# A change to a kernel

A Trainium2 kernel in raw Bass. Each change is traced through the code before it is run; then its result is given, and at the end why.

## The inputs

From the reference program:

~~~python
kernel_name = 'mk_early_fusion_d1_tok_img768_r4_fdeb7d'
~~~

The reference program's inputs, by name, type and shape:

~~~text
x: float32 [64, 1, 224, 224]
txt: float32 [64, 32, 192]
L0_tok_proj_w: float32 [96, 1, 16, 16]
L0_tok_proj_b: float32 [96]
L0_tok_off_w: float32 [512, 1, 16, 16]
L0_tok_off_b: float32 [512]
L0_tok_mod_w: float32 [256, 1, 16, 16]
L0_tok_mod_b: float32 [256]
L0_tok_reg_w: float32 [96, 1, 16, 16]
L0_attn_qkv_w: float32 [576, 192]
L0_attn_qkv_b: float32 [576]
L0_attn_grassman_scale: float32 []
L0_attn_conv_w: float32 [12, 24]
L0_attn_conv_b: float32 [12]
L0_attn_proj_w: float32 [192, 192]
L0_attn_proj_b: float32 [192]
L0_ffn_W1: float32 [768, 192]
L0_ffn_b1: float32 [768]
L0_ffn_W2: float32 [192, 768]
L0_ffn_b2: float32 [192]
L0_ffn_s_gelu: float32 []
L0_ffn_s_out: float32 []
~~~

## The kernel

This version passes the check below. Parts that the changes do not touch are left out, as marked.

~~~python
from contextlib import ExitStack
import concourse.bass as bass
from concourse import mybir
F32 = mybir.dt.float32
BF16 = mybir.dt.bfloat16
ALU = mybir.AluOpType
ACT = mybir.ActivationFunctionType
AX_X = mybir.AxisListType.X
B = 64
IMG = 224
PATCH = 16
GRID = IMG // PATCH
NP = GRID * GRID
NT = 32
N = NP + NT
D = 192
HALF = D // 2
K = PATCH * PATCH
H = 12
HD = D // H
HG = H // 2
C = HG * HD
FF = 768
EPS = 1e-5
T0, T1 = 128, N - 128
PAIRS = B * GRID * GRID // 2 // 128
WIN_R, WIN_C = PATCH + 2, 2 * PATCH + 2
CONV = 3 * K + HALF
NS = 10
NCH = -(-N // NS)
ROWS1 = 64
ONE_ROW = ROWS1 + NS * HG
EXW = NCH * NS * HG + 4
MAGIC = 12582912.0
def view(base, *dims):
    return bass.AP(base.tensor, base.offset, [list(base.ap[0]), *[list(d) for d in dims]])
class Tally:
    def __init__(self, base):
        self.value = base
    def next(self):
        self.value = self.value + 1
        return 1
def in_pairs(eng, steps, body):
    body(0, 0)
    body(0, 1)
    with eng.Fori(1, steps // 2) as i:
        body(i, 0)
        body(i, 1)
    if steps % 2:
        body(steps // 2, 0)
def pipelined(eng, steps, front, back):
    def two_steps(i):
        front(i, 1)
        back(i, 0)
        front(i + 1, 0)
        back(i, 1)
# ... lines 57 to 67 left out
def tokenize(nc, io, tokens, far):
    with ExitStack() as ctx:
        def sb(name, shape, dt=F32):
            return ctx.enter_context(nc.sbuf_tensor("a_" + name, shape, dt))
        def ps(name, shape):
            return ctx.enter_context(nc.psum_tensor("a_" + name, shape, F32))
        def sem(name):
            return ctx.enter_context(nc.semaphore(name))
        def two(make, name, *a):
            return [make(f"{name}{b}", *a) for b in range(2)]
# ... lines 78 to 113 left out
        def _(sp):
# ... lines 115 to 119 left out
            def load(i, b):
                g = 2 * i + b
                sp.wait_ge(conv_done[b][1], i)
                sp.dma_start(patch_t[b][:], io["patches_t"][g]).then_inc(patch_in[b], 16)
                sp.wait_ge(sampled_done[b], i)
                sp.dma_start(window[b][:], io["windows"][g]).then_inc(window_in[b], 16)
                if not (isinstance(i, int) and i == 0):
                    store(g - 2, b, i)
            def store(g, b, done):
                sp.wait_ge(token_done[b], done)
                sp.dma_start(tokens[g], token[b][:]).then_inc(stored[b], 16)
# ... lines 131 to 136 left out
        def _(pool):
            nc.gpsimd.memset(ones3[:], 1.0).then_inc(setup, 1)
# ... lines 139 to 144 left out
            def convolve(i, b):
                g = 2 * i + b
                pe.wait_ge(patch_in[b], 16 * (i + 1))
                for u in range(2):
                    pe.wait_ge(conv_read[u], g)
                    for out, lo, hi in ((off_ps[u], 0, 2 * K), (mod_ps[u], 2 * K, CONV)):
                        nc.tensor.matmul(out[:, 0:hi - lo], ones3[:], bias3[:, lo:hi], start=True, stop=False)
                        for c in range(2):
                            last = nc.tensor.matmul(out[:, 0:hi - lo], patch_t[b][:, c, u, :], conv_w[:, c, lo:hi],
                                                    start=False, stop=c == 1)
                    last.then_inc(conv_done[b][u], 1)
# ... lines 156 to 180 left out
                    def to(kind):
                        return view(hat[b][:, kind, 0, PATCH * u:], [2 * K, 2], [2 * PATCH, PATCH], [1, PATCH])
# ... lines 183 to 197 left out
            def copy_out(i, b):
                act.wait_ge(turned[b], i + 1)
                act.wait_ge(def_done[b], i)
                nc.scalar.activation(sampled_t[b][:], turn_ps[b][:], ACT.Copy).then_inc(turned_out[b], 1)
                act.wait_ge(def_done[b], i + 1)
                nc.scalar.activation(token[b][:, :, HALF:D],
                                     def_ps[b][:, 0:D].rearrange("p (u h) -> p u h", u=2),
                                     ACT.Copy).then_inc(token_done[b], 1)
# ... lines 206 to 226 left out
                def pixels(dx):
                    return view(window[b][:, 1 + dx:], [WIN_C, 3], [WIN_C, PATCH], [1, 2 * PATCH])
                def across(kind):
                    return view(hat[b][:, kind, 1, :], [0, 3], [2 * PATCH, PATCH], [1, 2 * PATCH])
                def rows(tile):
                    return tile[:].rearrange("p f (y x) -> p f y x", y=PATCH)
# ... lines 233 to 257 left out
def resample(nc, io, tokens, far):
    W = IMG + 2
    with ExitStack() as ctx:
        def sb(name, shape, dt=F32):
            return ctx.enter_context(nc.sbuf_tensor("r_" + name, shape, dt))
        def ps(name, shape):
            return ctx.enter_context(nc.psum_tensor("r_" + name, shape, F32))
        def sem(name):
            return ctx.enter_context(nc.semaphore("r_" + name))
        def two(make, name, *a):
            return [make(f"{name}{b}", *a) for b in range(2)]
# ... lines 269 to 369 left out
        def _(act):
            act.wait_ge(flag_done, 4)
            with act.If(act.value_load(flag[0:1, 0:1]) != 0):
                with act.Fori(0, PAIRS) as g:
                    for u in range(2):
                        act.wait_ge(conv_done, 2 * g + u + 1)
                        nc.scalar.activation(mask[:], mod_ps[:, 0:K], ACT.Sigmoid).then_inc(mask_done, 1)
                        nc.scalar.activation(token[:, u, 0:HALF], mod_ps[:, K:K + HALF], ACT.Copy).then_inc(token_done, 1)
                        act.wait_ge(turned, 2 * g + u + 1)
                        nc.scalar.activation(sampled_t[:], turn_ps[:, :, 0:128], ACT.Copy).then_inc(turned_out, 1)
                        act.wait_ge(def_done, 2 * g + u + 1)
                        nc.scalar.activation(token[:, u, HALF:D], def_ps[:, 0:HALF], ACT.Copy).then_inc(token_done, 1)
# ... lines 382 to 397 left out
                        def chained(ins):
                            ins.then_inc(step_done, step.next())
                            dve.wait_ge(step_done, step.value)
# ... lines 401 to 429 left out
def qkv(nc, io, tokens, scratch):
    img = tokens.rearrange("g p (u d) -> (g p u) d", u=2).rearrange("(b n) d -> b n d", n=NP)
    with ExitStack() as ctx:
        def sb(name, shape, dt=F32):
            return ctx.enter_context(nc.sbuf_tensor("b_" + name, shape, dt))
        def ps(name, shape):
            return ctx.enter_context(nc.psum_tensor("b_" + name, shape, F32))
        def sem(name):
            return ctx.enter_context(nc.semaphore("b_" + name))
        def two(make, name, *a):
            return [make(f"{name}{b}", *a) for b in range(2)]
# ... lines 441 to 471 left out
        def _(sp):
            sp.dma_start(w[:], io["qkv_w"]).then_inc(w_in, 16)
            sp.dma_start(ident[:], io["ident"]).then_inc(w_in, 16)
            def load(i, b):
                g = 2 * i + b
                sp.wait_ge(normed_done[b], i)
                sp.dma_start(h[b][:, 0, :], img[g, 0:T0]).then_inc(h_in[b], 16)
                sp.dma_start(h[b][0:NP - T0, 1, :], img[g, T0:NP]).then_inc(h_in[b], 16)
                sp.dma_start(h[b][NP - T0:T1, 1, :], io["txt"][g]).then_inc(h_in[b], 16)
            in_pairs(sp, B, load)
# ... lines 482 to 487 left out
            def store(i, b):
                g = 2 * i + b
                for t in range(2):
                    pool.wait_ge(qk_out[t], g + 1)
                pool.dma_start(scratch["top"][g], qk[b][0:HD, 0, :]).then_inc(top_stored[b], 16)
                pool.wait_ge(v_out[b], 2 * (i + 1))
                pool.dma_start(scratch["v"][g, 0:T0], v[b][:, 0]).then_inc(v_stored[b], 16)
                pool.dma_start(scratch["v"][g, T0:N], v[b][0:T1, 1]).then_inc(v_stored[b], 16)
                pool.wait_ge(gram_out[b], i + 1)
                pool.dma_start(scratch["gram"][g], gram[b][:]).then_inc(gram_stored[b], 16)
                pool.wait_ge(qk_t_out[b], i + 1)
                pool.dma_start(scratch["qk_t"][g], qk_t[b][:]).then_inc(qk_t_stored[b], 16)
# ... lines 500 to 565 left out
            def back(i, b):
                act.wait_ge(qk_used[b], i + 1)
                act.wait_ge(qk_t_stored[b], 16 * i)
                nc.scalar.activation(qk_t[b][:].rearrange("p (a c) n -> p a (c n)", a=2), turn_ps[0:C, :, 0:2 * N],
                                     ACT.Copy).then_inc(qk_t_out[b], 1)
# ... lines 571 to 603 left out
            def back(i, b):
                g = 2 * i + b
                dve.wait_ge(gram_done, g + 1)
                dve.wait_ge(gram_stored[b], 16 * i)
                nc.vector.tensor_copy(gram[b][:], gram_ps[0:C, 0:4 * C].rearrange("p (r c) -> p r c", r=4))\
                  .then_inc(gram_out[b], 1)
            pipelined(dve, B, front, back)
def scratch_tensors(nc):
    def dram(name, shape):
        return nc.dram_tensor("s_" + name, shape, F32, kind="Internal").ap()
    return {
        "top": dram("top", (B, HD, 2 * D)),
        "v": dram("v", (B, N, D)),
        "gram": dram("gram", (B, C, 4, C)),
        "qk_t": dram("qk_t", (B, C, 4, N)),
        "rinv": dram("rinv", (2, B, 2, C, HD)),
        "h2": dram("h2", (B * N, D)),
    }
def factor(nc, scratch):
    with ExitStack() as ctx:
        def sb(name, shape):
            return ctx.enter_context(nc.sbuf_tensor("c_" + name, shape, F32))
        def sem(name):
            return ctx.enter_context(nc.semaphore("c_" + name))
        S = HD * HD
# ... lines 629 to 643 left out
        def at(tile, row, column, rows, columns, by_row=HD, by_column=1):
            return view(tile[:, 0, HD * row + column:], [S, H], [by_row, rows], [by_column, columns])
        @block.sync
        def _(sp):
            for t in range(2):
                part = slice(B * t, B * t + B)
                sp.dma_start(top[part], scratch["top"][:, :, D * t:D * t + D]).then_inc(loaded, 16)
                for h in range(H):
                    f = HD * (h % HG)
                    sp.dma_start(gram[part, h, :].rearrange("b (i d) -> b i d", i=HD),
                                 scratch["gram"][:, f:f + HD, 2 * t + h // HG, f:f + HD]).then_inc(loaded, 16)
            sp.wait_ge(inv_done, 1)
            sp.dma_start(scratch["rinv"].rearrange("t b f c d -> (t b) (f c d)"),
                         out[:].rearrange("p h s -> p (h s)")).then_inc(stored, 16)
            sp.wait_ge(stored, 16)
        @block.gpsimd
        def _(pool):
            nc.gpsimd.memset(low[:], 0.0).then_inc(zeroed, 1)
            nc.gpsimd.memset(low_inv[:], 0.0).then_inc(zeroed, 1)
            pool.wait_ge(zeroed, 2)
            for tile in (low, low_inv):
                nc.gpsimd.memset(view(tile[:, 0, 0:], [S, H], [HD + 1, HD]), 1.0).then_inc(zeroed, 1)
        @block.scalar
        def _(act):
            act.wait_ge(diag_done, 1)
            nc.scalar.activation(root[:], view(gram[:, 0, 0:], [S, H], [HD + 1, HD]), ACT.Sqrt).then_inc(root_done, 1)
# ... lines 670 to 672 left out
            def chained(ins):
                ins.then_inc(step_done, step.next())
                dve.wait_ge(step_done, step.value)
# ... lines 676 to 723 left out
NPAIR = (NCH + 1) // 2
SPLIT = 5
HEAD_AT = 6
def attention_walk(eng, head, dots, mix, norm, turn, weigh, project):
    def pairs(before, at, after, lo, hi):
        def stage(step, p):
            if p < 0:
                if before:
                    step(*before, p + NPAIR)
            elif p < NPAIR:
                step(*at, p)
            elif after:
                step(*after, p - NPAIR)
        for p in range(lo, hi):
# ... lines 738 to 741 left out
            stage(turn, p - 2)
            if p in (HEAD_AT, HEAD_AT + 1) and after:
                head(*after, p - HEAD_AT)
            if p == 3 and before:
                weigh(*before)
            if p == 4 and before:
                project(*before)
    head(0, 0, 0)
# ... lines 750 to 753 left out
    def two_images(i):
        pairs(None, (i, 0), (i, 1), SPLIT, NPAIR)
        pairs((i, 0), (i, 1), None, 0, SPLIT)
        pairs(None, (i, 1), (i + 1, 0), SPLIT, NPAIR)
        pairs((i, 1), (i + 1, 0), None, 0, SPLIT)
# ... lines 759 to 770 left out
def attend(nc, io, tokens, scratch):
    img = tokens.rearrange("g p (u d) -> (g p u) d", u=2).rearrange("(b n) d -> b n d", n=NP)
    h2 = scratch["h2"].rearrange("(b n) d -> b n d", n=N)
    ROWS = NS * H
    NPAD = NCH * NS
    with ExitStack() as ctx:
        def sb(name, shape, dt=F32):
            return ctx.enter_context(nc.sbuf_tensor("d_" + name, shape, dt))
        def ps(name, shape):
            return ctx.enter_context(nc.psum_tensor("d_" + name, shape, F32))
        def sem(name):
            return ctx.enter_context(nc.semaphore("d_" + name))
        def two(make, name, *a):
            return [make(f"{name}{b}", *a) for b in range(2)]
# ... lines 785 to 825 left out
        def upto(g, p):
            value = g * NPAIR + p + 1
            return max(value, 0) if isinstance(value, int) else value
        def in_pair(p):
            return min(2, NCH - 2 * p)
        @block.sync
        def _(sp):
# ... lines 833 to 835 left out
            def load(i, b):
# ... lines 837 to 840 left out
                for t in range(2):
                    sp.dma_start(rinv[b][:, 2 * t:2 * t + 2, :], scratch["rinv"][t, g].rearrange("f c d -> c f d"))\
                      .then_inc(rinv_in[b], 16)
                if isinstance(i, int) and i == 0:
                    sp.wait_ge(setup, 2)
                sp.wait_ge(v32_done[b], i)
                sp.dma_start(v[b][:, 0], scratch["v"][g, 0:T0]).then_inc(v_in[b], 16)
                sp.dma_start(v[b][0:T1, 1], scratch["v"][g, T0:N]).then_inc(v_in[b], 16)
                sp.wait_ge(res_done[b], i)
                if not (isinstance(i, int) and i == 0):
                    store(g - 2, b)
                sp.dma_start(h[b][:, 0, :], img[g, 0:T0]).then_inc(h_in[b], 16)
                sp.dma_start(h[b][0:NP - T0, 1, :], img[g, T0:NP]).then_inc(h_in[b], 16)
                sp.dma_start(h[b][NP - T0:T1, 1, :], io["txt"][g]).then_inc(h_in[b], 16)
            def store(g, b):
                sp.dma_start(h2[g, 0:T0], res[b][:, 0, :]).then_inc(stored[b], 16)
                sp.dma_start(h2[g, T0:N], res[b][0:T1, 1, :]).then_inc(stored[b], 16)
# ... lines 858 to 879 left out
            def head(i, b, part):
                if part == 1:
                    return
                pool.wait_ge(rinv_in[b], 32 * (i + 1))
                pool.wait_ge(on_done[1 - b], i + b)
                nc.gpsimd.tensor_tensor(rinv_block[:], view(rinv[b][:, 0, :], [HD, 4], [0, HG], [1, HD]),
                                        view(head_of[:], [0, 4], [1, HG], [0, HD]), ALU.mult).then_inc(blocks_done[b], 1)
                pool.wait_ge(v_in[b], 32 * (i + 1))
                pool.wait_ge(weighed[b], i)
                pool.sem_inc(fence)
                nc.gpsimd.tensor_copy(view(v32[b][:, 0, 0, :], [4 * HD, H], [3 * HD, 2], [1, HD]),
                                      view(v[b][:, 0, :], [2 * HD, H], [HD, 2], [1, HD])).then_inc(v32_done[b], 1)
            def nothing(*_):
                pass
# ... lines 894 to 926 left out
            def mix(i, b, p):
                g = 2 * i + b
                pe.wait_ge(squared, upto(g, p))
                pe.wait_ge(exp_done, upto(g, p - 2))
                for c in range(in_pair(p)):
                    last = nc.tensor.matmul(mix_ps[p % 2][0:ROWS, N * c:N * c + N], mix_w[0:ONE_ROW + 1, :, :],
                                            square[p % 2][0:ONE_ROW + 1, c, :], start=True, stop=True)
                last.then_inc(mixed, 1)
            def turn(i, b, p):
                g = 2 * i + b
                pe.wait_ge(normed, upto(g, p))
                pe.wait_ge(turned_out, upto(g, p - 2))
                for c in range(in_pair(p)):
                    for t in range(2):
                        at = ROWS * (2 * t + c)
                        last = nc.tensor.transpose(turn_ps[p % 2][:, at:at + ROWS],
                                                   prob[p % 3][:, c, 128 * t:128 * t + 128], ident[0:ROWS, 0:ROWS])
                last.then_inc(turned, 1)
            def weigh(i, b):
                g = 2 * i + b
                pe.wait_ge(turned_out, upto(g, NPAIR - 1))
                pe.wait_ge(v32_done[b], i + 1)
                for x in range(H):
                    pair = x // 2
                    rows, c = 2 * HD * (pair % 3), pair // 3
                    for t, keys in tiles:
                        last = nc.tensor.matmul(out_ps[rows:rows + 2 * HD, N * c:N * c + N], v32[b][0:keys, t, x, :],
                                                prob_t[b][0:keys, t, x, 0:N], start=(x % 2, t) == (0, 0),
                                                stop=(x % 2, t) == (1, 1))
                last.then_inc(weighed[b], 1)
            def project(i, b):
                g = 2 * i + b
                pe.wait_ge(o_t_done, g + 1)
                for n, rows in tiles:
                    for c in range(2):
                        last = nc.tensor.matmul(out_ps[0:rows, D * n:D * n + D], o_t[0:C + 1 - c, c, T0 * n:T0 * n + rows],
                                                out_w[0:C + 1 - c, c, :], start=c == 0, stop=c == 1)
                last.then_inc(projected, 1)
            def nothing(*_):
                pass
# ... lines 967 to 970 left out
            def head(i, b, part):
                if part == 1:
                    return
                act.wait_ge(on_done[b], i + 1)
                nc.scalar.activation(k_on[b][:], k_ps[0:C, 0:2 * N].rearrange("p (c n) -> p c n", c=2),
                                     ACT.Copy).then_inc(k_on_done, 1)
            def dots(i, b, p):
                g = 2 * i + b
                act.wait_ge(dots_done, upto(g, p))
                act.wait_ge(mixed, upto(g, p - 2))
                n = in_pair(p)
                nc.scalar.activation(square[p % 2][0:ONE_ROW, 0:n, :],
                                     dots_ps[p % 2][0:ONE_ROW, 0:n * N].rearrange("p (c n) -> p c n", c=n),
                                     ACT.Square).then_inc(squared, 1)
            def mix(i, b, p):
                g = 2 * i + b
                act.wait_ge(lows_done, upto(g, p))
                act.wait_ge(turned, upto(g, p - 3))
                act.wait_ge(normed, upto(g, p - 2))
                for c in range(in_pair(p)):
                    last = nc.scalar.activation(prob[p % 3][:, c, 0:N], mix_ps[p % 2][0:ROWS, N * c:N * c + N], ACT.Exp,
                                                scale=-1.0, bias=low[p % 2][:, c:c + 1],
                                                accum_out=total[p % 2][:, c:c + 1])
                last.then_inc(exp_done, 1)
            def weigh(i, b):
                g = 2 * i + b
                act.wait_ge(weighed[b], i + 1)
                act.wait_ge(projected, g)
                nc.scalar.activation(o_t[0:C], out_ps[0:C, 0:2 * N].rearrange("p (c n) -> p c n", c=2),
                                     ACT.Copy).then_inc(o_t_done, 1)
            def nothing(*_):
                pass
            attention_walk(act, head, dots, mix, nothing, nothing, weigh, nothing)
        @block.vector
        def _(dve):
            dve.wait_ge(setup, 12)
            dve.wait_ge(const_in, 96)
            nc.vector.tensor_tensor(mix_sum[:], mix_raw[:, 0, :], mix_raw[:, 1, :], ALU.add).then_inc(mix_ready, 1)
            dve.wait_ge(mix_ready, 1)
            nc.vector.tensor_scalar(mix_sum[:], mix_sum[:], mix_scale[:], -1.0, ALU.mult, ALU.mult).then_inc(mix_ready, 1)
            dve.wait_ge(mix_ready, 2)
            nc.vector.tensor_tensor(mix_w[:], view(mix_sum[:], [1, H], [0, NS]), view(mix_here[:], [0, H], [1, NS]),
                                    ALU.mult).then_inc(mix_ready, 1)
            def head(i, b, half):
                dve.wait_ge(on_done[b], i + 1)
                nc.vector.tensor_tensor(view(spread[b][:, half, :], [HG, N], [1, HG]),
                                        view(q_ps[0:C, N * half:N * half + 1], [1, N], [0, HG]),
                                        view(head_of[:], [0, N], [1, HG]), ALU.mult).then_inc(spread_done, 1)
            def mix(i, b, p):
                g = 2 * i + b
                n = in_pair(p)
                dve.wait_ge(mixed, upto(g, p))
                dve.wait_ge(exp_done, upto(g, p - 2))
                nc.vector.tensor_reduce(low[p % 2][:, 0:n], mix_ps[p % 2][0:ROWS, 0:n * N].rearrange(
                    "p (c n) -> p c n", c=n), AX_X, ALU.min).then_inc(lows_done, 1)
            def norm(i, b, p):
                g = 2 * i + b
                n = in_pair(p)
                dve.wait_ge(exp_done, upto(g, p))
                nc.vector.reciprocal(inv[p % 2][:, 0:n], total[p % 2][:, 0:n]).then_inc(inv_done, 1)
                dve.wait_ge(inv_done, upto(g, p))
                for c in range(n):
                    last = nc.vector.tensor_scalar(prob[p % 3][:, c, 0:N], prob[p % 3][:, c, 0:N],
                                                   inv[p % 2][:, c:c + 1], None, ALU.mult)
                last.then_inc(normed, 1)
            def turn(i, b, p):
                g = 2 * i + b
                n = in_pair(p)
                dve.wait_ge(turned, upto(g, p))
                dve.wait_ge(weighed[b], i)
                for t in range(2):
                    last = nc.vector.tensor_copy(view(prob_t[b][:, t, 0, 2 * NS * p:], [NS, n], [NPAD, H], [1, NS]),
                                                 view(turn_ps[p % 2][:, 2 * ROWS * t:], [ROWS, n], [NS, H], [1, NS]))
                last.then_inc(turned_out, 1)
            def project(i, b):
                g = 2 * i + b
                dve.wait_ge(projected, g + 1)
                dve.wait_ge(h_in[b], 48 * (i + 1))
                dve.wait_ge(stored[b], 32 * i)
                for n, rows in tiles:
                    last = nc.vector.tensor_tensor(res[b][0:rows, n, :], out_ps[0:rows, D * n:D * n + D], h[b][0:rows, n, :],
                                                   ALU.add)
                last.then_inc(res_done[b], 1)
            def nothing(*_):
                pass
            attention_walk(dve, head, nothing, mix, norm, turn, nothing, project)
GROUP = 3
STEPS = B * N // (128 * GROUP)
def ffn(nc, io, scratch, out):
    T, FC = 128 * GROUP, FF // 128
    src = scratch["h2"].rearrange("(g p t) d -> g p t d", p=128, t=GROUP)
    dst = out.rearrange("b n d -> (b n) d").rearrange("(g p t) d -> g p t d", p=128, t=GROUP)
    with ExitStack() as ctx:
        def sb(name, shape, dt=F32):
            return ctx.enter_context(nc.sbuf_tensor("e_" + name, shape, dt))
        def ps(name, shape):
            return ctx.enter_context(nc.psum_tensor("e_" + name, shape, F32))
        def sem(name):
            return ctx.enter_context(nc.semaphore("e_" + name))
        def two(make, name, *a):
            return [make(f"{name}{b}", *a) for b in range(2)]
        ident = sb("ident", [128, 128])
        w1 = sb("w1", [C, 2, FF])
        w2 = sb("w2", [128, FC, D])
        w1q = sb("w1q", [C, 2, FF], BF16)
        w2q = sb("w2q", [128, FC, D], BF16)
        b1 = sb("b1", [128, FC])
        b2 = sb("b2", [128, D])
        s_gelu = sb("s_gelu", [128, 1])
        s_out = sb("s_out", [128, 1])
        eps = sb("eps", [128, 1])
        peak = sb("peak", [128, 4])
        peaks = sb("peaks", [128, 4])
        w_scale = sb("w_scale", [128, 2])
        w_inv = sb("w_inv", [128, 2])
        inv_gelu, inv_out, y_scale = sb("inv_gelu", [128, 1]), sb("inv_out", [128, 1]), sb("y_scale", [128, 1])
        h = two(sb, "h", [128, GROUP, D])
        h_again = two(sb, "h_again", [128, GROUP, D])
        bn_out = sb("stats", [128, 2 * GROUP, 6])
        moments = sb("moments", [128, 2 * GROUP, 2])
        std = sb("std", [128, 2 * GROUP])
        rstd = sb("rstd", [128, 2 * GROUP])
        normed = two(sb, "normed", [128, GROUP, D])
        rest = sb("rest", [C, 2, T])
        part = two(sb, "part", [C, 3, 2, T], BF16)
        act = [sb(f"act{k}", [128, T]) for k in range(3)]
        hidden = two(sb, "hidden", [128, FC, T], BF16)
        y = sb("y", [128, GROUP, D])
        res = two(sb, "res", [128, GROUP, D])
        norm_ps = ps("norm_ps", [128, 2, 512])
        hid_ps = [ps(f"hid_ps{k}", [128, 512]) for k in range(3)]
        y_ps = [ps(f"y_ps{t}", [128, 512]) for t in range(GROUP)]
        const_in, setup, w_step, w_peak, w_done = (sem(n) for n in ("const_in", "setup", "w_step", "w_peak", "w_done"))
        h_in, h_again_in, stored = two(sem, "h_in"), two(sem, "h_again_in"), two(sem, "stored")
        stats_done, moments_done, std_done, rstd_done = (sem(n) for n in (
            "stats_done", "moments_done", "std_done", "rstd_done"))
        normed_done, turned, hi_done, rest_done, mid_done, lo_done = (sem(n) for n in (
            "normed_done", "turned", "hi_done", "rest_done", "mid_done", "lo_done"))
        y_done, y_step, res_done = sem("y_done"), sem("y_step"), sem("res_done")
        hid_done, gelu_done, quant_step, int_done = (sem(n) for n in (
            "hid_done", "gelu_done", "quant_step", "int_done"))
        fence = sem("fence")
        block = ctx.enter_context(nc.Block())
        PAIR = STEPS // 2
        def atleast0(value):
            return max(value, 0) if isinstance(value, int) else value
        def walk(eng, stats_of, norm_of, step):
            def nothing(k):
                pass
            def two_steps(i, more):
                step(i, 0, lambda k: norm_of(i, 1, k), (lambda k: stats_of(i + 1, k)) if more else nothing)
                step(i, 1, (lambda k: norm_of(i + 1, 0, k)) if more else nothing, nothing)
            for k in range(3):
                stats_of(0, k)
            for k in range(3):
                norm_of(0, 0, k)
            two_steps(0, True)
            with eng.Fori(1, PAIR - 1) as i:
                two_steps(i, True)
            two_steps(PAIR - 1, False)
        @block.sync
        def _(sp):
            for tile, name in ((w1, "w1"), (w2, "w2"), (ident, "ident"), (b1, "b1"), (b2, "b2"), (s_gelu, "s_gelu"),
                               (s_out, "s_out")):
                sp.dma_start(tile[:], io[name]).then_inc(const_in, 16)
            def stats_of(i, k):
                if k != 0:
                    return
                sp.wait_ge(normed_done, atleast0(2 * i))
                for b in range(2):
                    sp.dma_start(h[b][:], src[2 * i + b]).then_inc(h_in[b], 16)
            def step(i, b, ahead, stats):
                stats(0)
                sp.wait_ge(res_done, atleast0(2 * i + b - 1))
                sp.dma_start(h_again[b][:], src[2 * i + b]).then_inc(h_again_in[b], 16)
            walk(sp, stats_of, lambda *_: None, step)
        @block.gpsimd
        def _(pool):
            nc.gpsimd.memset(eps[:], EPS).then_inc(setup, 1)
            nc.gpsimd.memset(peak[:], 0.0).then_inc(setup, 1)
            pool.wait_ge(w_peak, 4)
            nc.gpsimd.partition_all_reduce(peaks[:], peak[:], 128, bass.bass_isa.ReduceOp.absmax).then_inc(setup, 1)
            def store(i, b):
                pool.wait_ge(res_done, 2 * i + b + 1)
                pool.dma_start(dst[2 * i + b], res[b][:]).then_inc(stored[b], 16)
            in_pairs(pool, STEPS, store)
            for b in range(2):
                pool.wait_ge(stored[b], 16 * STEPS // 2)
        @block.tensor
        def _(pe):
            pe.wait_ge(const_in, 112)
            pe.wait_ge(w_done, 2)
            def norm_of(i, b, k):
                if k != 0:
                    return
                g = 2 * i + b
                pe.wait_ge(normed_done, g + 1)
                pe.wait_ge(rest_done, g)
                for c in range(2):
                    for t in range(GROUP):
                        last = nc.tensor.transpose(norm_ps[0:C, c, 128 * t:128 * t + 128],
                                                   normed[b][:, t, C * c:C * c + C], ident[:])
                last.then_inc(turned, 1)
            def layer1(i, b, f):
                g = 2 * i + b
                pe.wait_ge(gelu_done, atleast0(FC * g + f - 2))
                for r in range(3):
                    for c in range(2):
                        last = nc.tensor.matmul(hid_ps[f % 3][:, 0:T], w1q[:, c, 128 * f:128 * f + 128],
                                                part[b][:, r, c, :], start=(r, c) == (0, 0), stop=(r, c) == (2, 1))
                last.then_inc(hid_done, 1)
            def layer2(g, b, t):
                if t == 0:
                    pe.wait_ge(int_done, FC * (g + 1))
                    pe.wait_ge(y_step, 4 * g)
                for f in range(FC):
                    last = nc.tensor.matmul(y_ps[t][:, 0:D], hidden[b][:, f, 128 * t:128 * t + 128], w2q[:, f, :],
                                            start=f == 0, stop=f == FC - 1)
                if t == GROUP - 1:
                    last.then_inc(y_done, 1)
            def step(i, b, ahead, stats):
                g = 2 * i + b
                first = isinstance(g, int) and g == 0
                pe.wait_ge(lo_done, g + 1)
                pe.wait_ge(mid_done, g + 1)
                for f in range(FC):
                    layer1(i, b, f)
                    if f == 0:
                        ahead(0)
                    if 2 <= f < 2 + GROUP and not first:
                        layer2(g - 1, 1 - b, f - 2)
            walk(pe, lambda *_: None, norm_of, step)
            for t in range(GROUP):
                layer2(STEPS - 1, 1, t)
        @block.scalar
        def _(act_eng):
            act_eng.wait_ge(setup, 1)
            act_eng.wait_ge(const_in, 112)
            act_eng.wait_ge(w_done, 2)
            def stats_of(i, k):
                if k != 1:
                    return
                act_eng.wait_ge(moments_done, 2 * GROUP * (i + 1))
                act_eng.wait_ge(rstd_done, i)
                nc.scalar.activation(std[:], moments[:, :, 1], ACT.Sqrt, bias=eps[:]).then_inc(std_done, 1)
            def norm_of(i, b, k):
                g = 2 * i + b
                if k == 1:
                    act_eng.wait_ge(turned, g + 1)
                    act_eng.wait_ge(hid_done, atleast0(FC * (g - 1)))
                    nc.scalar.activation(part[b][:, 0], norm_ps[0:C, :, 0:T], ACT.Copy).then_inc(hi_done, 1)
                if k == 2:
                    act_eng.wait_ge(rest_done, g + 1)
                    nc.scalar.activation(part[b][:, 1], rest[:], ACT.Copy).then_inc(mid_done, 1)
            def integers(g, b, f):
                act_eng.wait_ge(quant_step, 2 * (FC * g + f) + 2)
                act_eng.wait_ge(y_done, atleast0(g - 1))
                nc.scalar.activation(hidden[b][:, f, :], act[f % 3][:], ACT.Copy, bias=-MAGIC).then_inc(int_done, 1)
            def step(i, b, ahead, stats):
                g = 2 * i + b
                first = isinstance(g, int) and g == 0
                for f in range(FC):
                    act_eng.wait_ge(hid_done, FC * g + f + 1)
                    act_eng.wait_ge(int_done, atleast0(FC * g + f - 2))
                    nc.scalar.activation(act[f % 3][:], hid_ps[f % 3][:, 0:T], ACT.Gelu, scale=w_scale[:, 0:1],
                                         bias=b1[:, f:f + 1]).then_inc(gelu_done, 1)
                    if f >= 2:
                        integers(g, b, f - 2)
                    elif not first:
                        integers(g - 1, 1 - b, f + FC - 2)
                    if f in (1, 2):
                        ahead(f)
                    if f == 4:
                        stats(1)
            walk(act_eng, stats_of, norm_of, step)
            for f in (FC - 2, FC - 1):
                integers(STEPS - 1, 1, f)
        @block.vector
        def _(dve):
            dve.wait_ge(const_in, 112)
            dve.wait_ge(setup, 2)
            for n, (w, rows) in enumerate(((w1, C), (w2, 128))):
                flat = w[:].rearrange("p a b -> p (a b)")
                for m, op in enumerate((ALU.max, ALU.min)):
                    nc.vector.tensor_reduce(peak[0:rows, 2 * n + m:2 * n + m + 1], flat, AX_X, op).then_inc(w_peak, 1)
            dve.wait_ge(setup, 3)
            step = Tally(0)
            def chained(ins):
                ins.then_inc(w_step, step.next())
                dve.wait_ge(w_step, step.value)
            chained(nc.vector.tensor_tensor(w_scale[:], view(peaks[:], [2, 2]), view(peaks[:, 1:2], [2, 2]), ALU.max))
            chained(nc.vector.tensor_scalar(w_scale[:], w_scale[:], 1.0 / 127.0, None, ALU.mult))
            chained(nc.vector.reciprocal(w_inv[:], w_scale[:]))
            chained(nc.vector.reciprocal(inv_gelu[:], s_gelu[:]))
            chained(nc.vector.reciprocal(inv_out[:], s_out[:]))
            chained(nc.vector.tensor_tensor(y_scale[:], s_gelu[:], w_scale[:, 1:2], ALU.mult))
            for n, (w, q, rows) in enumerate(((w1, w1q, C), (w2, w2q, 128))):
                chained(nc.vector.tensor_scalar(w[:], w[:], w_inv[0:rows, n:n + 1], 127.0, ALU.mult, ALU.min))
                chained(nc.vector.tensor_scalar(w[:], w[:], -127.0, MAGIC, ALU.max, ALU.add))
                nc.vector.tensor_scalar(q[:], w[:], -MAGIC, None, ALU.add).then_inc(w_done, 1)
            def stats_of(i, k):
                if k == 2:
                    dve.wait_ge(std_done, i + 1)
                    dve.wait_ge(normed_done, 2 * i)
                    nc.vector.reciprocal(rstd[:], std[:]).then_inc(rstd_done, 1)
                if k != 0:
                    return
                for b in range(2):
                    dve.wait_ge(h_in[b], 16 * (i + 1))
                dve.wait_ge(moments_done, 2 * GROUP * i)
                for t in range(2 * GROUP):
                    last = nc.vector.bn_stats(bn_out[:, t, :], h[t // GROUP][:, t % GROUP, :])
                last.then_inc(stats_done, 1)
                dve.wait_ge(stats_done, i + 1)
                dve.wait_ge(std_done, i)
                dve.wait_ge(normed_done, 2 * i)
                dve.sem_inc(fence)
                for t in range(2 * GROUP):
                    nc.vector.bn_aggr(moments[:, t, :], bn_out[:, t, :]).then_inc(moments_done, 1)
            def norm_of(i, b, k):
                g = 2 * i + b
                if k == 0:
                    dve.wait_ge(rstd_done, i + 1)
                    dve.wait_ge(moments_done, 2 * GROUP * (i + 1))
                    dve.wait_ge(turned, atleast0(g - 1))
                    for t in range(GROUP):
                        at = GROUP * b + t
                        last = nc.vector.tensor_scalar(normed[b][:, t, :], h[b][:, t, :], moments[:, at, 0:1],
                                                       rstd[:, at:at + 1], ALU.subtract, ALU.mult)
                    last.then_inc(normed_done, 1)
                if k == 1:
                    dve.wait_ge(hi_done, g + 1)
                    dve.wait_ge(mid_done, g)
                    dve.wait_ge(lo_done, g)
                    nc.vector.tensor_tensor(rest[:], norm_ps[0:C, :, 0:T], part[b][:, 0], ALU.subtract)\
                      .then_inc(rest_done, 1)
                if k == 2:
                    dve.wait_ge(rest_done, g + 1)
                    dve.wait_ge(mid_done, g + 1)
                    nc.vector.tensor_tensor(part[b][:, 2], rest[:], part[b][:, 1], ALU.subtract).then_inc(lo_done, 1)
            def output(g, b, i, k):
                if k == 0:
                    dve.wait_ge(y_done, g + 1)
                    dve.wait_ge(res_done, g)
                    for t in range(GROUP):
                        last = nc.vector.scalar_tensor_tensor(out=y[:, t, :], in0=y_ps[t][:, 0:D], scalar=y_scale[:],
                                                              in1=b2[:], op0=ALU.mult, op1=ALU.add)
                    last.then_inc(y_step, 1)
                    return
                dve.wait_ge(y_step, 4 * g + k)
                if k == 1:
                    nc.vector.tensor_scalar(y[:], y[:], inv_out[:], 127.0, ALU.mult, ALU.min).then_inc(y_step, 1)
                if k == 2:
                    nc.vector.tensor_scalar(y[:], y[:], -128.0, MAGIC, ALU.max, ALU.add).then_inc(y_step, 1)
                if k == 3:
                    nc.vector.tensor_scalar(y[:], y[:], -MAGIC, s_out[:], ALU.add, ALU.mult).then_inc(y_step, 1)
                if k == 4:
                    dve.wait_ge(h_again_in[b], 16 * (i + 1))
                    dve.wait_ge(stored[b], 16 * i)
                    nc.vector.tensor_tensor(res[b][:], y[:], h_again[b][:], ALU.add).then_inc(res_done, 1)
            def step(i, b, ahead, stats):
                g = 2 * i + b
                first = isinstance(g, int) and g == 0
                ahead(0)
                for f in range(FC):
                    a = act[f % 3]
                    dve.wait_ge(gelu_done, FC * g + f + 1)
                    nc.vector.tensor_scalar(a[:], a[:], inv_gelu[:], 127.0, ALU.mult, ALU.min).then_inc(quant_step, 1)
                    if f == 1:
                        ahead(1)
                    if f == 3:
                        ahead(2)
                    if f == 2:
                        stats(0)
                    if f == FC - 1 and not first:
                        output(g - 1, 1 - b, i + b - 1, 0)
                    dve.wait_ge(quant_step, 2 * (FC * g + f) + 1)
                    nc.vector.tensor_scalar(a[:], a[:], -128.0, MAGIC, ALU.max, ALU.add).then_inc(quant_step, 1)
                if not first:
                    for k in range(1, 5):
                        output(g - 1, 1 - b, i + b - 1, k)
                stats(2)
            walk(dve, stats_of, norm_of, step)
            for k in range(5):
                output(STEPS - 1, 1, PAIR - 1, k)
def clear_semaphores(nc, numbers):
    with nc.Block() as block:
        @block.gpsimd
        def _(pool):
            pool.sem_clear(numbers)
def build(nc, io, out):
    tokens = nc.dram_tensor("s_tokens", (PAIRS, 128, 2 * D), F32, kind="Internal").ap()
    scratch = scratch_tensors(nc)
    with nc.sbuf_tensor("far", [128, 2], F32) as far:
        used = tokenize(nc, io, tokens, far)
        resample(nc, io, tokens, far)
    clear_semaphores(nc, used)
    qkv(nc, io, tokens, scratch)
    factor(nc, scratch)
    attend(nc, io, tokens, scratch)
    ffn(nc, io, scratch, out)
def laid_out(x, txt, L0_tok_proj_w, L0_tok_proj_b, L0_tok_off_w, L0_tok_off_b, L0_tok_mod_w, L0_tok_mod_b,
             L0_tok_reg_w, L0_attn_qkv_w, L0_attn_qkv_b, L0_attn_grassman_scale, L0_attn_conv_w, L0_attn_conv_b,
             L0_attn_proj_w, L0_attn_proj_b, L0_ffn_W1, L0_ffn_b1, L0_ffn_W2, L0_ffn_b2, L0_ffn_s_gelu,
             L0_ffn_s_out):
    import numpy as np
    x = np.asarray(x)
    f = x.dtype
    padded = np.zeros((B, IMG + 2, IMG + 2), f)
    padded[:, 1:-1, 1:-1] = x[:, 0]
    windows = np.empty((B, GRID, GRID // 2, WIN_R, WIN_C), f)
    for r in range(GRID):
        for c in range(GRID // 2):
            windows[:, r, c] = padded[:, PATCH * r:PATCH * r + WIN_R, 2 * PATCH * c:2 * PATCH * c + WIN_C]
    patches = x.reshape(B, GRID, PATCH, GRID // 2, 2, PATCH).transpose(0, 1, 3, 2, 5, 4)
    patches = patches.reshape(PAIRS, 128, 2, 128, 2).transpose(0, 3, 2, 4, 1)
    unit = np.arange(PAIRS * 128).reshape(PAIRS, 128, 1)
    side = np.arange(2)
    corners = np.empty((PAIRS, 128, 2, 3), f)
    corners[..., 0] = unit // (GRID // 2) % GRID * PATCH
    corners[..., 1] = unit % (GRID // 2) * 2 * PATCH + side * PATCH
    corners[..., 2] = unit // (GRID * GRID // 2) * (IMG + 2) ** 2
    in_patch = np.empty((128, 2, K), f)
    in_patch[:, 0], in_patch[:, 1] = np.arange(K) // PATCH, np.arange(K) % PATCH
    off_w, off_b = np.asarray(L0_tok_off_w).reshape(K, 2, K), np.asarray(L0_tok_off_b).reshape(K, 2)
    conv_w = np.concatenate([off_w[:, 0], off_w[:, 1], np.asarray(L0_tok_mod_w).reshape(K, K),
                             np.asarray(L0_tok_proj_w).reshape(HALF, K)])
    conv_b = np.concatenate([off_b[:, 0], off_b[:, 1], np.asarray(L0_tok_mod_b), np.asarray(L0_tok_proj_b)])
    def chunks(w, rows):
        w = np.asarray(w)
        return w.T.reshape(-1, rows, w.shape[0]).transpose(1, 0, 2)
    def with_bias(w, b):
        out = np.zeros((C + 1, 2, w.shape[0]), f)
        out[:C] = chunks(w, C)
        out[C, 0] = b
        return out
    mix_w, mix_b = np.asarray(L0_attn_conv_w), np.asarray(L0_attn_conv_b)
    mix = np.zeros((128, 2, H), f)
    mix_scale = np.ones((128, 1), f)
    mix_here = np.zeros((128, NS), f)
    for half in range(2):
        for n in range(NS):
            for c in range(HG):
                row = ROWS1 * half + n * HG + c
                mix[row, 0] = mix_w[:, HG * half + c]
                mix[row, 1] = mix_w[:, H + HG * half + c]
                mix_scale[row] = L0_attn_grassman_scale
                mix_here[row, n] = 1
    mix[ONE_ROW, 0] = mix_b
    mix_here[ONE_ROW] = 1
    head_of = np.zeros((C, HG), f)
    head_of[np.arange(C), np.arange(C) // HD] = 1
    rep = lambda a, n: np.ascontiguousarray(np.broadcast_to(np.asarray(a), (128, n)))
    return {
        "windows": windows.reshape(PAIRS, 128, WIN_R * WIN_C),
        "patches_t": patches,
        "conv_w": chunks(conv_w, 128),
        "conv_b": conv_b[None],
        "padded": padded.reshape(-1, 1),
        "corners": corners,
        "in_patch": in_patch,
        "reg_w": chunks(np.asarray(L0_tok_reg_w).reshape(HALF, K), 128),
        "ident": np.eye(128, dtype=f),
        "txt": np.asarray(txt),
        "qkv_w": with_bias(L0_attn_qkv_w, L0_attn_qkv_b),
        "out_w": with_bias(L0_attn_proj_w, L0_attn_proj_b),
        "mix": mix,
        "mix_scale": mix_scale,
        "mix_here": mix_here,
        "head_of": head_of,
        "w1": chunks(L0_ffn_W1, C),
        "b1": np.asarray(L0_ffn_b1).reshape(FF // 128, 128).T,
        "w2": chunks(L0_ffn_W2, 128),
        "b2": rep(L0_ffn_b2, D),
        "s_gelu": rep(L0_ffn_s_gelu, 1),
        "s_out": rep(L0_ffn_s_out, 1),
    }
def kernel(**inputs):
    import numpy as np
    import concourse.bacc as bacc
    from concourse.bass_utils import run_bass_kernel_spmd
    nc = bacc.Bacc("TRN2", target_bir_lowering=False, num_devices=1)
    arrays = {name: np.ascontiguousarray(a) for name, a in laid_out(**inputs).items()}
    io = {name: nc.dram_tensor(name, a.shape, mybir.dt.from_np(a.dtype), kind="ExternalInput").ap()
          for name, a in arrays.items()}
    out = nc.dram_tensor("out", (B, N, D), F32, kind="ExternalOutput").ap()
    build(nc, io, out)
    r = run_bass_kernel_spmd(nc, [arrays], core_ids=[0])
    return r.results[0]["out"]
~~~

## The check

Each version is built for the chip and then run in the instruction-level simulator with its race detector on. The run must end, and the outputs must be finite and agree with the reference within bounds. A version can fail by a data race, a semaphore race, a deadlock, NaN or inf, wrong values, a read of memory that it has not written, or a refusal by the build. The simulator fills memory that was never written with NaN and refuses most reads of bytes that still belong to an earlier tile. The race detector takes semaphore waits and drains, with what follows from them, as order. Queue order serves between TensorE's matmuls and transposes, except in the row-tile case below; on another engine it does not order a compute instruction's write after an earlier compute instruction's read, whatever the distance. It also counts as data races, when nothing orders them, two engines on one PSUM bank and 32-partition quadrant, reads included; two matmuls from different row tiles of one tiling mode into one bank and quadrant; and two Pool instructions in which different Q7 cores both read or both write the same 16 partitions, the cores being counted from each operand's start partition. A wait on an engine's compute instruction covers its earlier compute instructions. Most reads of SBUF or PSUM bytes last written under another tensor's name are refused, padding included.

## Change 1, to the kernel above

~~~diff
--- before.py
+++ after.py
@@ -1330,7 +1330,7 @@
                     nc.vector.tensor_tensor(res[b][:], y[:], h_again[b][:], ALU.add).then_inc(res_done, 1)
             def step(i, b, ahead, stats):
                 g = 2 * i + b
-                first = isinstance(g, int) and g == 0
+                early = isinstance(g, int) and g < 2
                 ahead(0)
                 for f in range(FC):
                     a = act[f % 3]
@@ -1342,17 +1342,15 @@
                         ahead(2)
                     if f == 2:
                         stats(0)
-                    if f == FC - 1 and not first:
-                        output(g - 1, 1 - b, i + b - 1, 0)
+                    if f < 5 and not early:
+                        output(g - 2, b, i - 1, f)
                     dve.wait_ge(quant_step, 2 * (FC * g + f) + 1)
                     nc.vector.tensor_scalar(a[:], a[:], -128.0, MAGIC, ALU.max, ALU.add).then_inc(quant_step, 1)
-                if not first:
-                    for k in range(1, 5):
-                        output(g - 1, 1 - b, i + b - 1, k)
                 stats(2)
             walk(dve, stats_of, norm_of, step)
-            for k in range(5):
-                output(STEPS - 1, 1, PAIR - 1, k)
+            for b in range(2):
+                for k in range(5):
+                    output(STEPS - 2 + b, b, PAIR - 1, k)
 def clear_semaphores(nc, numbers):
     with nc.Block() as block:
         @block.gpsimd
~~~

### Trace

1. The diff, hunk by hunk.
   - Hunk 1, DVE `step` in `ffn`: `first` (g == 0) becomes `early` (g < 2 as an int).
   - Hunk 2, same function: `output(g - 1, 1 - b, i + b - 1, 0)` at f == FC - 1, and k = 1..4 after the loop, are removed. In their place `output(g - 2, b, i - 1, f)` runs for f = 0..4 inside the f loop. It touches `y_ps` (three banks), `y`, `res[b]`, `h_again[b]`, and the semaphores `y_done`, `y_step`, `res_done`, `h_again_in[b]`, `stored[b]`.
   - Hunk 2, tail: one `output(STEPS - 1, ...)` becomes two, for g = STEPS - 2 and STEPS - 1.

2. Constants. N = 196 + 32 = 228, STEPS = 64 * 228 / 384 = 38, PAIR = 19, FC = 768 / 128 = 6. The walk runs `two_steps(0, True)`, then Fori i = 1..17, then `two_steps(18, False)`. Steps g = 0 and 1 are ints, so both are early. From i = 1, g is a register value, so `early` is False. At i = 18, g is 36 or 37, also not early. The tail handles outputs 36 and 37. Outputs 0..37 are each made once.

3. Are the indices of the moved output right? `output(g - 2, b, i - 1, k)` for g = 2i + b gives image 2(i-1) + b, whose parity is b. The waits become `h_again_in[b]` >= 16 * i and `stored[b]` >= 16 * (i - 1). For g = 2 these are 16 and 0. SP has issued one `h_again[0]` load by then, in its step 0. The tail uses PAIR - 1 = 18 with b = 0 and 1, giving g = 36 and 37. The indices are consistent.

4. Does SP overwrite `h_again[b]` too early, or wait for something too late? SP step g waits `res_done` >= 2i + b - 1 = g - 1, then loads into `h_again[b]`. For g = 2 it waits for 1, which is the k = 4 add of output(0), the last reader of `h_again[0]`. The bytes are protected. In SP's order `stats(0)` comes before that wait, so the h loads for i + 1 do not hang on the same step's output. At SP step 4 the loads come behind SP step 3's wait for `res_done` >= 2, met in DVE step 3 at f = 4, before DVE step 4 asks for those h tiles at f = 2. No cycle through SP.

5. Is the chain inside `y` still ordered? k = 0 waits `y_done` >= g' + 1 and `res_done` >= g', where g' = g - 2. For k >= 1 the wait is `y_step` >= 4 * g' + k. For g' = 0: k = 0 brings `y_step` to 1, k = 1 waits for 1 and brings 2, k = 2 brings 3, k = 3 brings 4, and k = 4 waits for 4. Each in-place pass over `y` follows a wait on the previous pass. This holds.

6. Who else depends on `y_step`? On TensorE, `layer2` at t == 0 has `pe.wait_ge(int_done, FC * (g + 1))` and `pe.wait_ge(y_step, 4 * g)`. It is called in PE step g as `layer2(g - 1, 1 - b, f - 2)` for f = 2, 3, 4, so PE step g waits for `y_step` >= 4 * (g - 1). That value needs k = 0..3 of output(g - 2). Before the change those were issued at the end of DVE step g - 1. Now they lie in DVE step g at f = 0..3. The question is whether DVE can reach f = 3 of step g while PE stands at f = 2 of step g.

7. First trips. PE step 0 calls no layer2. PE step 1 calls `layer2(0, 0, 0)` after layer1 f = 2, waiting `int_done` >= 6 and `y_step` >= 0. The second is met at once. ACT issues integers(0, .., 4) and (0, .., 5) in its step 1 at f = 0 and 1, so `int_done` reaches 6. `y_done` becomes 1. DVE steps 0 and 1 issue no output, so `y_step` stays 0. Nothing stalls here.

8. Trip g = 2 on PE. Order: layer1 f = 0 (`hid_done` 13), ahead(0), layer1 f = 1 (14), layer1 f = 2 (15), then `layer2(1, 1, 0)`, which waits `int_done` >= 12 and `y_step` >= 4. Only after it comes layer1 f = 3, whose increment would bring `hid_done` to 16. `int_done` 12 is reached by ACT integers(1, .., 5) in its step 2 at f = 1.

9. Trip g = 2 on DVE. f = 0 waits `gelu_done` >= 13, then output k = 0 brings `y_step` to 1. f = 1 waits for 14, and k = 1 brings 2. f = 2 waits for 15, and k = 2 brings 3. f = 3 begins with `dve.wait_ge(gelu_done, FC * g + f + 1)` = 16, ahead of both the quant and the k = 3 output. `y_step` is 3 at that point.

10. Can ACT provide `gelu_done` 16 without PE? ACT at g = 2, f = 3 runs `act_eng.wait_ge(hid_done, FC * g + f + 1)`, that is 16. Only `last.then_inc(hid_done, 1)` in layer1 raises it, and the sixteenth increment belongs to layer1(g = 2, f = 3). No other line increments `hid_done` or `gelu_done`.

11. The ring closes. PE waits for `y_step` 4 (it is 3). DVE, which would issue the fourth increment, waits for `gelu_done` 16 (it is 15). ACT waits for `hid_done` 16 (it is 15), which PE issues only after its own wait. Each engine takes its stream in order, and a semaphore wait holds all that follows it, so timing cannot open the ring.

12. Could something else fail before this point? `y_ps` for image 0 is read by k = 0 after `y_done` 1, and PE's rewrite is held by `y_step`, so the banks are not shared in time. `hidden[b]` is guarded in `integers` by `y_done` >= g - 1, which for g = 2 is 1, already met. `rest` and `part` are guarded by `hid_done`, `hi_done`, `mid_done`, `lo_done` and `rest_done` as before. ahead(0), ahead(1) and ahead(2) in step 2 use values from f = 0..2 or the step's start: `normed_done` 4 comes from DVE ahead(0), `turned` 4 from PE ahead(0) after f = 0, `hi_done` 4 from ACT at f = 1. No earlier stall and no race appears. The new operands are the old ones with other indices, so the build has no new instruction form to refuse.

13. Weighing. The moved index arithmetic, the `y` chain and the `h_again` reuse all close. The PE wait `y_step` >= 4 * g in `layer2` does not: it now depends on work that DVE issues only after a gelu of the same step, fed by a later layer1 on PE. The stall is certain, at g = 2, the first trip of the Fori in `ffn`. The forecast is a deadlock among TensorE, ScalarE and VectorE.

Verdict before the run: it deadlocks (chance of passing: 2 in 100).

### Result

The version deadlocked.

~~~text
DeadlockException: Deadlock detected!
simulate(): machine quiescent with 18 timeline(s) still parked — deadlock:
  Core 0: DVE waits for ACT, ACT waits for PE, PE waits for DVE.
  The program has branches, so an instruction said to be still to come may never run.
  Core 0: DVE is stuck at I-7134 (TensorScalarPtr, kernel.py:1338): e_gelu_done (Sem130) is 15 and must be >= 16. ACT I-6594 (Activation, kernel.py:1235) adds 1 on each pass of its loop, and ACT is stuck in that loop at I-6648; 23 more instructions would add to it.
  Core 0: ACT is stuck at I-6648 (EventSemaphore, just before kernel.py:1235): e_hid_done (Sem131) is 15 and must be >= 16. PE I-6159 (Matmult, kernel.py:
~~~

## Trying a fix

Step 11 found this ring: DVE's `e_gelu_done` and ACT's `e_hid_done` are both 15 of 16; the message is cut before PE's wait. `layer2` needs only freed `y_ps`, so it should wait for output(g - 1)'s k = 0, count 4 * g - 3, keeping the new schedule.

~~~diff
--- before.py
+++ after.py
@@ -1183,5 +1183,5 @@
                 if t == 0:
                     pe.wait_ge(int_done, FC * (g + 1))
-                    pe.wait_ge(y_step, 4 * g)
+                    pe.wait_ge(y_step, atleast0(4 * g - 3))
                 for f in range(FC):
                     last = nc.tensor.matmul(y_ps[t][:, 0:D], hidden[b][:, f, 128 * t:128 * t + 128], w2q[:, f, :],
~~~

The k = 0 pass is the only reader of `y_ps`. It follows `gelu_done` for f = 0, which PE feeds before `layer2`, so the ring opens. Later `y_step` increments are chained behind the counted one. In the tail, `layer2(37)` waits for 145, which output(36) supplies at k = 0. The `res_done`, `h_again` and `stored` waits look backwards only. The remaining risk is an ordering that the stronger wait supplied unseen; none appears in the printed lines. Chance of passing: 93 in 100.

The patched version passed the check.

The run confirms that waiting for k = 0 opens the ring and that the check finds no race or second stall; the patched version was not run on a chip. The patch cures the fault and gives up no part of the change. "`layer2` needs only freed `y_ps`" holds for its wait on `y_step`; `pe.wait_ge(int_done, FC * (g + 1))` is needed too. The printed lines of `ffn` show no second wait with the same fault.

## Why change 1 failed

Each queue stops at an unmet wait, as the code and the message show, so a count must not rest on work fed from behind its own wait. Before the change, the increments that `layer2(g, ...)` awaited were issued in DVE step g, fed by layer1 calls ahead of that wait. The Trainium skill's page on debugging hangs lists unsatisfiable semaphore waits as a cause, so a chip would likely hang too (not run).

The trace in hindsight. The forecast was right, and steps 8 to 11 decided it. The printed part of the message breaks off before PE's own line, so the `y_step` values rest on the code. The result settles that nothing earlier stopped the run, as step 12 held. The patched version keeps the moved index arithmetic, the `y` chain and the `h_again` reuse of steps 3 to 5, so its pass agrees with closing them.

To carry over. When a change delays a consumer stage by a step, recount each wait elsewhere on that stage's semaphore: find where the needed increment is now issued, and whether reaching it requires work queued behind the wait. A buffer's reuse needs order after every earlier use of its bytes, on each engine that uses them, and nothing later; here the increment on the last k = 0 read of `y_ps` gives it, since that read follows the matmuls through `y_done` and a wait on it covers the reads before it on VectorE.
